# Two-layer transformer forward with mixture-of-experts and ternary feed-forward layers

A Trainium2 kernel in raw Bass, and a series of changes to it. Each change is traced through the code, then its result is given.

The kernel runs two transformer layers over T = 2048 tokens on one core, written as one instruction stream per engine with hand-placed semaphores. Layer one has causal attention in chunks of two heads and a top-2 expert layer whose weighted results `weighted_sums` adds into `acc`. Layer two has rotary attention on stacked bf16 parts, looped over `G1` groups of four heads, and a feed-forward layer with ternary weights and a squared ReLU. The tensor engine fills PSUM banks. The vector and scalar engines evacuate them, Pool supplies powers and residual adds, and counted waits order each reuse of a buffer.

## The inputs

The reference program's inputs, by name, type and shape:

~~~text
L0_attn_x: float32 [2, 1024, 128]
L0_attn_wq: float32 [1024, 128]
L0_attn_wk: float32 [1024, 128]
L0_attn_wv: float32 [1024, 128]
L0_attn_wo: float32 [128, 1024]
L0_ffn_router_w: float32 [128, 8]
L0_ffn_router_b: float32 [8]
L0_ffn_w1: float32 [8, 128, 256]
L0_ffn_b1: float32 [8, 256]
L0_ffn_w2: float32 [8, 256, 128]
L0_ffn_b2: float32 [8, 128]
L1_attn_qkv: float32 [384, 128]
L1_attn_wo: float32 [128, 128]
L1_ffn_fast_b: float32 [16, 16]
L1_ffn_w_fc: float32 [512, 128]
L1_ffn_w_proj: float32 [128, 512]
L1_ffn_u: float32 [512, 16]
L1_ffn_v: float32 [16, 128]
L1_ffn_gate: float32 []
~~~

## The kernel

This version passes the check below. Parts that the changes do not touch are left out, as marked.

~~~python
from contextlib import ExitStack
import numpy as np
import concourse.bass as bass
from concourse import mybir
F32 = mybir.dt.float32
BF16 = mybir.dt.bfloat16
U32 = mybir.dt.uint32
ALU = mybir.AluOpType
ACT = mybir.ActivationFunctionType
AX = mybir.AxisListType
P = 128
B, S, D = 2, 1024, 128
T = B * S
NT = T // P
ST = S // P
BANK = 512
TPB = BANK // P
NB = T // BANK
HEADS = 16
DH0 = 64
HPC = P // DH0
CH0 = HEADS // HPC
DH1 = D // HEADS
HPG = 4
G1 = HEADS // HPG
E, TOPK, F0 = 8, 2, 256
CAP = -(-T * TOPK * 5 // (E * 4))
FC0 = F0 // P
UNITS = FC0 * NB
F1 = 512
FC1 = F1 // P
RANK = 16
NPROB = 3
TBANKS = 3
QUEUED = 4
NMASK = 4
EPS = 1e-5
MASKED = -1e30
F32R = mybir.dt.float32r
PARTS = 3
STACK = PARTS * PARTS * DH1
KIB = 1024
REGION = 148
C_IDENT, C_CAUSAL, C_UPPER, C_IOTA, C_END = 0, 128, 256, 384, 392
# ... lines 45 to 52 left out
def rotary_table():
    inv = (1.0 / np.float32(10000.0) ** (np.arange(0, DH1, 2, dtype=np.float32) / np.float32(DH1))).astype(np.float32)
    angle = np.arange(S, dtype=np.float32)[None, :] * inv[:, None]
    cos, sin = np.cos(angle), np.sin(angle)
    cos8, sin8 = np.concatenate([cos, cos]), np.concatenate([-sin, sin])
    return np.ascontiguousarray(np.stack([np.tile(cos8, (HEADS, 1)), np.tile(sin8, (HEADS, 1))], 1), np.float32)
# ... lines 59 to 82 left out
    def project(self, step, b, u):
        self.add(step, "P", (b, u // 2, u % 2), ["act"] if u // 2 == 2 else ["act", "dve"])
    def add(self, step, what, args, engines):
        for e in engines:
            self.copied[e] += 1
        self.at_step[step].append(len(self.rounds))
        self.rounds.append((what, args, {e: self.copied[e] for e in engines}))
    def group(self, i):
        return i // self.heads
    def ends_group(self, i):
        return 0 <= i < self.n and self.items[i][2] == self.heads - 1
    def copies_until(self, step):
        last = {}
        for r in range(len(self.rounds)):
            if any(r in self.at_step[x] for x in range(step + 1)):
                last.update(self.rounds[r][2])
        return last
# ... lines 100 to 107 left out
def build(nc, x, w0, wo0, router_w, router_b, w1, b1, w2, b2, wl1, wo1, fast_bT, w_fc, w_proj, uT, v, gate,
          consts, rotary, out):
    with ExitStack() as ctx:
        def sb(name, shape, dt=F32):
            return ctx.enter_context(nc.sbuf_tensor(name, shape, dt))
        def sem(name):
            return ctx.enter_context(nc.semaphore(name))
        region_at = -(-nc.sbuf_base // 64) * 64
        sb("region", [P, (REGION * KIB + region_at - nc.sbuf_base) // 4 + 8])
        def at(kib, name, shape, dt=F32):
            return nc.alloc_sbuf_tensor_at(name, shape, dt, offset=region_at + kib * KIB)
# ... lines 119 to 140 left out
        QS = at(64, "QS", [P, B, HPG, S], BF16)
        KS = at(80, "KS", [P, B, HPG, S], BF16)
# ... lines 143 to 145 left out
        parts = at(136, "parts", [P, 2, PARTS, S], BF16)
        relu = at(0, "relu", [P, FC1, T])
        X = sb("X", [P, NT, D])
        xn = sb("xn", [P, NT, D])
        xnT = sb("xnT", [P, T])
        stats = sb("stats", [P, 2, NT, 6])
        mv = sb("mv", [P, 2, NT, 2])
        rstd = sb("rstd", [P, 2, NT])
        power = sb("power", [P, TPB])
        cst = sb("cst", [P, C_END])
        identb = sb("identb", [P, P], BF16)
        causalb = sb("causalb", [P, P], BF16)
        upperb = sb("upperb", [P, P], BF16)
        onesb = sb("onesb", [P, P], BF16)
        onesf = sb("onesf", [1, P])
        ident = cst[:, C_IDENT:C_IDENT + P]
        den = sb("den", [P, 4, HPG])
        rden = sb("rden", [P, 2, HPG])
        rdb = sb("rdb", [P, 2, P])
        rs = sb("rs", [P, 2, P])
        nmax = sb("nmax", [P, 4])
        scratch = sb("scratch", [1, 3])
        credit = sb("credit", [1, 2])
        m1 = sb("m1", [P, NT])
        idxf = sb("idxf", [P, NT, TOPK])
        gsum = sb("gsum", [P, NT])
        wcol = sb("wcol", [P, 2, NT])
        w0s = sb("w0s", [P, 3, P])
        wo0s = sb("wo0s", [P, CH0, D])
        rws = sb("rws", [P, E])
        rbs = sb("rbs", [1, E])
        w1s = sb("w1s", [P, 2, F0])
        w2s = sb("w2s", [P, 2, FC0, D])
        b1s = sb("b1s", [P, E, FC0])
# ... lines 180 to 186 left out
        gates = sb("gates", [RANK, 1])
        wfc = sb("wfc", [P, FC1, D])
        wpj = sb("wpj", [P, F1])
        wq_t = sb("wq_t", [P, 2, F1])
        wsc, half_up, half_down = (sb(n, [P, FC1 + 1]) for n in ("wsc", "half_up", "half_down"))
        lowA = sb("lowA", [RANK, D])
        w1e = wq_t[:, 0, :]
        w2e = wq_t[:, 1, :].rearrange("p (c d) -> p c d", c=FC1)
        split = nc.dram_tensor("split", (2, PARTS, D, T), BF16, kind="Internal").ap()
        pS = [ctx.enter_context(nc.psum_tensor(f"pS{i}", [P, 2 * BANK], F32)) for i in range(2)]
        pT = [ctx.enter_context(nc.psum_tensor(f"pT{i}", [P, BANK], F32)) for i in range(TBANKS)]
        pO = ctx.enter_context(nc.psum_tensor("pO", [P, BANK], F32))
# ... lines 199 to 211 left out
        x_added = [sem(f"x_added{k}") for k in range(5)]
        xn_ready = [sem(f"xn_ready{k}") for k in range(5)]
        tr_done = [sem(f"tr_done{k}") for k in range(5)]
        xnT_ready = [sem(f"xnT_ready{k}") for k in range(5)]
        y_done = [sem(f"y_done{k}") for k in range(5)]
        names = ["s", "mx", "z", "p", "t", "cp_act", "cp_dve", "rd1", "rd", "o", "rs", "n"]
        A = [{n: sem(f"a{k}_{n}") for n in names} for k in range(2)]
# ... lines 219 to 223 left out
        lg_done = sem("lg_done")
        r_ = sem("router_step")
        ex_ready = sem("ex_ready")
        rank_done = sem("rank_done")
        wgt_ready = sem("wgt_ready")
        wgT_done, wgT_ready = sem("wgT_done"), sem("wgT_ready")
        b2_done = sem("b2_done")
        wcol_ready = sem("wcol_ready")
        up_done, h_ready, down_done, added = sem("up_done"), sem("h_ready"), sem("down_done"), sem("added")
        q_d, q_p = sem("scales_ready"), sem("quant_step")
        lowA_done, lowA_ready = sem("lowA_done"), sem("lowA_ready")
        w1e_done, w2e_done, we_ready = sem("w1e_done"), sem("w2e_done"), sem("we_ready")
        fc_done, relu_ready, sq_pool, sq_dve = sem("fc_done"), sem("relu_ready"), sem("sq_pool"), sem("sq_dve")
        stored = sem("stored")
        L = [Attention(HPC, ["act", "dve"], True), Attention(HPG, ["act"], False)]
        first = Attention(HPC, ["act"], False)
        first.rounds, first.at_step, first.copied = [], [[]], {"act": 0, "dve": 0}
        for u in range(6):
            first.project(0, 0, u)
        AHEAD = [{"t": len(first.rounds), **first.copied}, {"t": 0, "act": 0, "dve": 0}]
        block = ctx.enter_context(nc.Block())
        @block.sync
        def _(sp):
            for j in range(NB):
                sp.dma_start(X[:, j * TPB:(j + 1) * TPB, :],
                             x[j * BANK:(j + 1) * BANK, :].rearrange("(n p) d -> p n d", p=P)).then_inc(ld_x, 16)
            sp.dma_start(cst[:, :], consts).then_inc(ld_c, 16)
            sp.dma_start(w0s[:, :, :], w0[0, :, :, :]).then_inc(ld_w0, 16)
# ... lines 252 to 268 left out
            sp.dma_start(w0s[:, :, :], w0[0, :, :, :]).then_inc(ld_w0, 16)
            sp.wait_ge(y_done[1], NB)
            sp.dma_start(cs[:, :, :], rotary).then_inc(ld_rot, 16)
            with sp.Fori(0, E // 2 - 1) as t:
                for e in range(2):
                    sp.wait_ge(up_done, (t * 2 + e) * UNITS + UNITS)
                    sp.dma_start(w1s[:, e, :], w1[bass.ds(t * 2 + 2 + e, 1), :, :].rearrange("o p f -> p (o f)")).then_inc(ld_w1[e], 16)
                    sp.wait_ge(down_done, (t * 2 + e) * NB + NB)
                    sp.dma_start(w2s[:, e, :, :], w2[bass.ds(t * 2 + 2 + e, 1), :, :].rearrange("o (c p) d -> p (o c) d", p=P)).then_inc(ld_w2[e], 16)
            def stacks(b, g):
                def heads(w, parts):
                    return split[w, parts, bass.ds(g * (HPG * DH1), HPG * DH1), b * S:(b + 1) * S]\
                        .rearrange("k (h d) s -> k d h s", h=HPG)
# ... lines 282 to 301 left out
            for j in range(NB):
                sp.wait_ge(x_added[4], j + 1)
                sp.dma_start(out[j * BANK:(j + 1) * BANK, :].rearrange("(n p) d -> p n d", p=P),
                             X[:, j * TPB:(j + 1) * TPB, :]).then_inc(stored, 16)
            sp.wait_ge(stored, 16 * NB)
        @block.gpsimd
        def _(pool):
            def powers(k):
                for what, j in stage_order(k):
                    if what == "y moments":
                        power_of(k, 0, j)
                    if what == "y norm":
                        t = slice(j * TPB, (j + 1) * TPB)
                        pool.wait_ge(yn_ready[k], j + 1)
                        pool.tensor_tensor(X[:, t, :], X[:, t, :], yn[:, j % 2, :, :], ALU.add).then_inc(x_added[k], 1)
                    if what == "x moments":
                        power_of(k, 1, j)
            def power_of(k, w, j):
                r = rstd[:, w, j * TPB:(j + 1) * TPB]
                pool.wait_ge(var[w][k], j + 1)
                pool.tensor_tensor(r, r, power[:, :], ALU.pow).then_inc(rst[w][k], 1)
            pool.memset(power[:, :], -0.5).then_inc(zeros_ready, 1)
            for j, counted in enumerate((A[0]["n"], A[1]["n"])):
                pool.memset(credit[:, j:j + 1], 0.0).then_inc(counted, 1)
            pool.wait_ge(zeros_ready, 1)
            powers(0)
            pool.memset(onesb[:, :], 1.0).then_inc(zeros_ready, 1)
            pool.memset(onesf[:, :], 1.0).then_inc(zeros_ready, 1)
            steps = [0]
            def link(i):
                steps[0] += 1
                i.then_inc(q_p, 1)
                pool.wait_ge(q_p, steps[0])
            def ternary(w, n, t0, t1):
                scale, up, down = wsc[:, n:n + 1], half_up[:, n:n + 1], half_down[:, n:n + 1]
                pool.tensor_scalar(t0, w, up, None, ALU.is_gt)
                link(pool.tensor_scalar(t1, w, down, None, ALU.is_lt))
                link(pool.tensor_tensor(t0, t0, t1, ALU.subtract))
                link(pool.tensor_tensor(t0, t0, w, ALU.subtract))
                link(pool.tensor_tensor(t0, t0, w, ALU.add))
                link(pool.tensor_scalar(w, t0, scale, None, ALU.mult))
            pool.wait_ge(q_d, 4)
            for f in range(FC1):
                ternary(wfc[:, f, :], f, wq_t[:, 0, 0:D], wq_t[:, 1, 0:D])
            ternary(wpj[:, :], FC1, wq_t[:, 0, :], wq_t[:, 1, :])
            powers(1)
            pool.wait_ge(y_done[1], NB)
            pool.wait_ge(rst[1][1], NB)
            pool.memset(QS[64:P, :, :, :], 0.0).then_inc(zeros_ready, 1)
            pool.memset(KS[64:P, :, :, :], 0.0).then_inc(zeros_ready, 1)
            pool.wait_ge(zeros_ready, 5)
            powers(2)
            pool.wait_ge(ld_rot, 16)
            for i in range(4):
                pool.wait_ge(proj1_copied, 4 * i + 4)
                pool.tensor_tensor(rot[:, 2 * i + 1, :], rot[:, 2 * i + 1, :], cs[:, 1, :], ALU.mult).then_inc(rope_sin, 1)
            pool.memset(Vz[:, :, :, :], 0.0).then_inc(vz_ready, 1)
            powers(3)
            for u in range(0, FC1 * NB, 2):
                f, j = u % FC1, u // FC1
                r = relu[:, f, j * BANK:(j + 1) * BANK]
                pool.wait_ge(relu_ready, u + 1)
                pool.tensor_tensor(r, r, r, ALU.mult).then_inc(sq_pool, 1)
            powers(4)
        @block.scalar
        def _(act):
            def copies_T(k):
                for j in range(NB):
                    act.wait_ge(tr_done[k], j + 1)
                    nc.scalar.copy(xnT[:, j * BANK:(j + 1) * BANK], bank[4 + j]).then_inc(xnT_ready[k], 1)
            def projected(a, args, p):
                b, what, j = args
                cols = slice(j * BANK, (j + 1) * BANK)
                if what == 0:
                    i = nc.scalar.mul(QTh[:, b, cols], p, DH0 ** -0.5)
                elif what == 1:
                    nc.scalar.copy(Kzh[0:DH0, b, 0, cols], p[0:DH0, :])
                    i = nc.scalar.copy(Kzh[DH0:P, b, 1, cols], p[DH0:P, :])
                else:
                    i = nc.scalar.copy(V0[:, b, j * TPB:(j + 1) * TPB, :], p)
                i.then_inc(a["cp_act"], 1)
            def attention(k, it):
                a, plan, ahead = A[k], L[k], AHEAD[k]
                PT = PT0 if k == 0 else PT1
                for i in range(plan.n + 2):
                    for r in plan.at_step[i]:
                        what, args, copies = plan.rounds[r]
                        if "act" not in copies:
                            continue
                        act.wait_ge(a["t"], it * plan.n_rounds + ahead["t"] + r + 1)
                        if what == "P":
                            projected(a, args, pT[r % TBANKS][:, :])
                            continue
                        item, k0, nk = args
                        h, g = plan.items[item][2], plan.group(item)
                        if g >= 2:
                            act.wait_ge(a["o"], it * plan.groups + g - 1)
                        nc.scalar.copy(PT[:, g % 2, h, k0 * P:(k0 + nk) * P], pT[r % TBANKS][:, 0:nk * P])\
                            .then_inc(a["cp_act"], 1)
                    if i < plan.n:
                        b, qt, h = plan.items[i]
                        n, g = (qt + 1) * P, plan.group(i)
                        if i >= NPROB:
                            act.wait_ge(a["t"], it * plan.n_rounds + ahead["t"] + plan.round_of[i - NPROB] + 1)
                        if g >= 4 and h == 0:
                            act.wait_ge(a["rd1"], it * plan.groups + g - 3)
                        act.wait_ge(a["mx"], it * plan.n + i + 1)
                        src, sign = (pS[i % 2], 1.0) if k == 0 else (Sm[:, i % NMASK, :], -1.0)
                        nc.scalar.activation(probs[:, i % NPROB, 0:n], src[:, 0:n], ACT.Exp,
                                             bias=nmax[:, i % 4:i % 4 + 1], scale=sign,
                                             accum_out=den[:, g % 4, h:h + 1]).then_inc(a["p"], 1)
# ... lines 413 to 420 left out
            act.wait_ge(w1e_done, 1)
            nc.scalar.copy(w1e[:, :], bank[5]).then_inc(we_ready, 1)
            act.wait_ge(w2e_done, 1)
            nc.scalar.copy(w2e[:, :, :], bank[6]).then_inc(we_ready, 1)
            copies_T(1)
            act.wait_ge(r_, 2)
# ... lines 427 to 435 left out
            for j in range(NB):
                act.wait_ge(wgT_done, j + 1)
                nc.scalar.copy(wgT[:, j * BANK:(j + 1) * BANK], bank[4 + j][0:E, :]).then_inc(wgT_ready, 1)
            with act.Fori(0, E // 2 - 1) as t:
                gelus(t * 2 + 1, 1)
# ... lines 441 to 443 left out
            def part(i, j):
# ... lines 445 to 448 left out
                else:
                    act.wait_ge(part_v, 2 * i + 1)
                nc.scalar.copy(parts[:, i % 2, j, :], rot[:, 2 * i, :]).then_inc(part_a, 1)
            for u in range(20):
                act.wait_ge(proj1, u + 1)
                if u < 16:
                    nc.scalar.copy(rot[:, u // 2, (u % 2) * BANK:(u % 2 + 1) * BANK], bank[u % 8]).then_inc(proj1_copied, 1)
                else:
                    nc.scalar.copy(V1[:, (u - 16) * TPB:(u - 15) * TPB, :], bank[u % 4]).then_inc(proj1_copied, 1)
                if u in (9, 11, 13, 15):
                    part((u - 9) // 4, (u - 9) // 2 % 2)
            for i in (2, 3):
                part(i, 0)
                part(i, 1)
                act.wait_ge(part_v, 2 * i + 2)
                act.wait_ge(part_a, 2 * i + 2)
                act.dma_start(split[i % 2, :, :, S:2 * S].rearrange("k p s -> p k s"), parts[:, i % 2, :, :])\
                    .then_inc(part_stored[i % 2], 16)
            act.wait_ge(part_stored[0], 32)
            act.wait_ge(part_stored[1], 32)
            with act.Fori(0, G1) as g:
                attention(1, g)
            copies_T(3)
            for u in range(FC1 * NB):
                f, j = u % FC1, u // FC1
                act.wait_ge(fc_done, u + 1)
                nc.scalar.activation(relu[:, f, j * BANK:(j + 1) * BANK], bank[4 + u % 4], ACT.Relu).then_inc(relu_ready, 1)
        @block.vector
        def _(dve):
            def moments(k, w, j, tile):
                for n in range(j * TPB, (j + 1) * TPB):
                    i = nc.vector.bn_stats(stats[:, w, n, :], tile(n))
                i.then_inc(st[w][k], 1)
                dve.wait_ge(st[w][k], 2 * j + 1)
                for n in range(j * TPB, (j + 1) * TPB):
                    i = nc.vector.bn_aggr(mv[:, w, n, :], stats[:, w, n, :])
                i.then_inc(st[w][k], 1)
                dve.wait_ge(st[w][k], 2 * j + 2)
                nc.vector.tensor_scalar_add(rstd[:, w, j * TPB:(j + 1) * TPB], mv[:, w, j * TPB:(j + 1) * TPB, 1], EPS)\
                    .then_inc(var[w][k], 1)
            def norm(k, w, j, tile, to, done):
                dve.wait_ge(rst[w][k], j + 1)
                for n in range(j * TPB, (j + 1) * TPB):
                    i = nc.vector.tensor_scalar(to(n), tile(n), mv[:, w, n, 0:1], rstd[:, w, n:n + 1],
                                                ALU.subtract, ALU.mult)
                i.then_inc(done, 1)
            def norm_stage(k, y, y_ready):
                for what, j in stage_order(k):
                    if what == "y moments":
                        y_ready(j)
                        moments(k, 0, j, y)
                    if what == "y norm":
                        if j >= 2:
                            dve.wait_ge(x_added[k], j - 1)
                        norm(k, 0, j, y, lambda n: yn[:, j % 2, n % TPB, :], yn_ready[k])
                    if what == "x moments":
                        if k > 0:
                            dve.wait_ge(x_added[k], j + 1)
                        else:
                            dve.wait_ge(ld_x, 16 * (j + 1))
                        moments(k, 1, j, lambda n: X[:, n, :])
                    if what == "x norm":
                        norm(k, 1, j, lambda n: X[:, n, :], lambda n: xn[:, n, :], xn_ready[k])
            def y_tile(n):
                return bank[n // TPB][:, (n % TPB) * P:(n % TPB + 1) * P]
# ... lines 514 to 523 left out
            def attention(k, it, put):
                a, plan, ahead = A[k], L[k], AHEAD[k]
                PT = PT0 if k == 0 else PT1
                def factors_out(g):
                    dve.wait_ge(a["o"], it * plan.groups + g + 1)
                    nc.vector.tensor_copy(rs[:, g % 2, :], pO[:, P:2 * P]).then_inc(a["rs"], 1)
                def outputs(g):
                    dve.wait_ge(a["rs"], it * plan.groups + g + 1)
                    nc.vector.tensor_tensor(put(*plan.order[g]), pO[:, 0:P], rs[:, g % 2, :], ALU.mult).then_inc(a["n"], 1)
                def reciprocals(g):
                    dve.wait_ge(a["p"], it * plan.n + (g + 1) * plan.heads)
                    nc.vector.reciprocal(rden[:, g % 2, 0:plan.heads], den[:, g % 4, 0:plan.heads]).then_inc(a["rd1"], 1)
# ... lines 536 to 543 left out
                def mask(i):
                    n = (plan.items[i][1] + 1) * P
                    dve.wait_ge(a["s"], it * plan.n + i + 1)
                    if i >= NMASK:
                        dve.wait_ge(a["p"], it * plan.n + i - NMASK + 1)
                    nc.vector.tensor_scalar(Zb[:, i % NMASK, 0:n], pS[i % 2][:, 0:n], 0.0, MASKED,
                                            ALU.is_equal, ALU.mult).then_inc(a["z"], 1)
                def maximum(i):
                    n = (plan.items[i][1] + 1) * P
                    if k == 0:
                        dve.wait_ge(a["s"], it * plan.n + i + 1)
                        if i >= 4:
                            dve.wait_ge(a["p"], it * plan.n + i - 3)
                        nc.vector.tensor_reduce(nmax[:, i % 4:i % 4 + 1], pS[i % 2][:, 0:n], AX.X, ALU.max,
                                                negate=True).then_inc(a["mx"], 1)
                    else:
                        dve.wait_ge(a["z"], it * plan.n + i + 1)
                        nc.vector.memset(scratch[:, 0:1], 0.0)
                        nc.vector.tensor_tensor_reduce(Sm[:, i % NMASK, 0:n], pS[i % 2][:, 0:n], Zb[:, i % NMASK, 0:n],
                                                       -(DH1 ** -0.5), 3e38, ALU.add, ALU.min,
                                                       nmax[:, i % 4:i % 4 + 1]).then_inc(a["mx"], 1)
                for i in range(plan.n + QUEUED + 2):
                    finished = plan.ends_group(i - QUEUED - 1)
                    summed = plan.ends_group(i - 2)
                    if finished:
                        factors_out(plan.group(i - QUEUED - 1))
                    if i < plan.n and k == 1:
                        mask(i)
                    if finished:
                        outputs(plan.group(i - QUEUED - 1))
# ... lines 574 to 607 left out
            nc.vector.tensor_reduce(wsc[:, 0:FC1], wfc[:, :, :], AX.X, ALU.add, apply_absolute_value=True)
            nc.vector.tensor_reduce(wsc[:, FC1:FC1 + 1], wpj[:, :], AX.X, ALU.add, apply_absolute_value=True).then_inc(q_d, 1)
            dve.wait_ge(q_d, 1)
            nc.vector.tensor_scalar(wsc[:, 0:FC1], wsc[:, 0:FC1], 1.0 / D, 1e-5, ALU.mult, ALU.max)
            nc.vector.tensor_scalar(wsc[:, FC1:FC1 + 1], wsc[:, FC1:FC1 + 1], 1.0 / F1, 1e-5, ALU.mult, ALU.max).then_inc(q_d, 1)
            dve.wait_ge(q_d, 2)
            nc.vector.tensor_scalar(half_up[:, :], wsc[:, :], 0.5, None, ALU.mult).then_inc(q_d, 1)
            nc.vector.tensor_scalar(half_down[:, :], wsc[:, :], -0.5, None, ALU.mult).then_inc(q_d, 1)
            with dve.Fori(0, CH0) as c:
                attention(0, c, lambda b, qt: attnT[:, b, bass.ds(c, 1), qt * P:(qt + 1) * P].rearrange("p o q -> p (o q)"))
            def y_ready(k):
                return lambda j: dve.wait_ge(y_done[k], j + 1)
# ... lines 620 to 647 left out
            nc.vector.tensor_copy(selb[:, :, :], sel0)
            nc.vector.tensor_tensor(wgt, sel0, ex, ALU.mult)
            nc.vector.memset(before[:, 0, :], 0.0).then_inc(r_, 1)
            for n in range(1, NT):
# ... lines 652 to 659 left out
            nc.vector.tensor_tensor(wgt, wgt, gsum[:, :].rearrange("p (n o) -> p n o", o=1).to_broadcast([P, NT, E]),
                                    ALU.mult).then_inc(r_, 1)
            dve.wait_ge(rank_done, 1)
            nc.vector.tensor_scalar(keep, bank[5][:, 0:NT * E].rearrange("p (n e) -> p n e", n=NT),
                                    float(CAP), None, ALU.is_lt).then_inc(r_, 1)
            dve.wait_ge(r_, 12 + NT)
            nc.vector.tensor_tensor(wgt, wgt, keep, ALU.mult).then_inc(wgt_ready, 1)
            dve.wait_ge(wgt_ready, 1)
            for j in range(NB):
                dve.wait_ge(b2_done, j + 1)
                nc.vector.tensor_copy(acc[:, j * TPB:(j + 1) * TPB, :], bank[4 + j].rearrange("p (n d) -> p n d", n=TPB))\
                    .then_inc(added, TPB)
            def weighted_sums(t, more):
                dve.wait_ge(added, t * (2 * NT) + NT)
                nc.vector.memset(scratch[:, 0:1], 0.0)
                for e in range(2):
                    nc.vector.tensor_copy(wcol[:, e, :], wgt[:, :, bass.ds(t * 2 + e, 1)].rearrange("p n o -> p (n o)"))\
                        .then_inc(wcol_ready, 1)
                for e in range(2):
                    if more:
                        dve.wait_ge(h_ready, (t * 2 + e) * UNITS + UNITS)
                        nc.vector.memset(scratch[:, 1 + e:2 + e], 0.0)
                        nc.vector.tensor_copy(b1e[:, e, :], b1s[:, bass.ds(t * 2 + 2 + e, 1), :].rearrange("p o f -> p (o f)"))\
                            .then_inc(b1_ready, 1)
                    dve.wait_ge(wcol_ready, t * 2 + 2)
                    for n in range(NT):
                        if n % TPB == 0:
                            dve.wait_ge(down_done, (t * 2 + e) * NB + n // TPB + 1)
                        nc.vector.scalar_tensor_tensor(acc[:, n, :], bank[4 + n // TPB][:, (n % TPB) * P:(n % TPB + 1) * P],
                                                       wcol[:, e, n:n + 1], acc[:, n, :], ALU.mult, ALU.add).then_inc(added, 1)
            with dve.Fori(0, E // 2 - 1) as t:
                weighted_sums(t, True)
            weighted_sums(E // 2 - 1, False)
            norm_stage(2, lambda n: acc[:, n, :], lambda j: dve.wait_ge(added, E * NT + (j + 1) * TPB))
            dve.wait_ge(ld_rot, 16)
            def left(i, j):
                to = rot[:, 2 * i, :] if j == 0 else parts[:, i % 2, 2, :]
                dve.wait_ge(part_a, 2 * i + j + 1)
                nc.vector.tensor_tensor(to, rot[:, 2 * i, :], parts[:, i % 2, j, :], ALU.subtract).then_inc(part_v, 1)
            for i in range(5):
                if i < 4:
                    dve.wait_ge(proj1_copied, 4 * i + 2)
                    nc.vector.tensor_tensor(rot[:, 2 * i, :], rot[:, 2 * i, :], cs[:, 0, :], ALU.mult).then_inc(rope, 1)
                if i >= 1:
                    left(i - 1, 0)
                if i < 4:
                    dve.wait_ge(rope, 2 * i + 1)
                    dve.wait_ge(rope_sin, i + 1)
                    nc.vector.tensor_tensor(rot[:, 2 * i, :], rot[:, 2 * i, :], rot[:, 2 * i + 1, :], ALU.add).then_inc(rope, 1)
                if i >= 1:
                    left(i - 1, 1)
            dve.wait_ge(proj1_copied, 20)
            dve.wait_ge(vz_ready, 1)
            with dve.Fori(0, G1) as g:
                dve.wait_ge(A[1]["n"], g * L[1].groups + 1)
                nc.vector.memset(scratch[:, 0:1], 0.0)
                nc.vector.tensor_copy(
                    Vz[:, :, :, :].rearrange("p b t (h w) -> p (b t) h w", h=HPG)[:, :, :, 0:DH1],
                    V1[:, :, bass.ds(g * (HPG * DH1), HPG * DH1)].rearrange("p t (h w) -> p t h w", h=HPG)).then_inc(vz_ready, 1)
                attention(1, g, lambda b, qt: attn1T[:, b, bass.ds(g, 1), qt * P:(qt + 1) * P].rearrange("p o q -> p (o q)"))
            norm_stage(3, y_tile, y_ready(3))
            for u in range(1, FC1 * NB, 2):
                f, j = u % FC1, u // FC1
                r = relu[:, f, j * BANK:(j + 1) * BANK]
                dve.wait_ge(relu_ready, u + 1)
                nc.vector.tensor_tensor(r, r, r, ALU.mult).then_inc(sq_dve, 1)
            norm_stage(4, y_tile, y_ready(4))
        @block.tensor
        def _(pe):
            def transposes(k):
                for n in range(NT):
                    if n % TPB == 0:
                        pe.wait_ge(xn_ready[k], n // TPB + 1)
                    i = nc.tensor.transpose(bank[4 + n // TPB][:, (n % TPB) * P:(n % TPB + 1) * P], xn[:, n, :], ident)
                    if n % TPB == TPB - 1:
                        i.then_inc(tr_done[k], 1)
            def project(args, p):
                b, what, j = args
                if what < 2:
                    return nc.tensor.matmul(p, w0s[:, what, :], xnT[:, b * S + j * BANK:b * S + (j + 1) * BANK],
                                            start=True, stop=True)
                for t in range(TPB):
                    col = b * S + j * BANK + t * P
                    m = nc.tensor.matmul(p[:, t * P:(t + 1) * P], xnT[:, col:col + P], w0s[:, 2, :],
                                         start=True, stop=True)
                return m
            def values(k, it, g, i):
                a, plan, ahead = A[k], L[k], AHEAD[k]
                w = P // plan.heads
                PT, V = (PT0, V0) if k == 0 else (PT1, Vz)
# ... lines 750 to 762 left out
            def attention(k, it):
                a, plan, ahead = A[k], L[k], AHEAD[k]
                for i in range(plan.n + QUEUED + 1):
                    if i < plan.n:
                        b, qt, h = plan.items[i]
                        q = slice(qt * P, (qt + 1) * P)
                        if k == 0 and i == plan.n // B:
                            for e2, done in plan.copies_until(i - QUEUED + 2).items():
                                pe.wait_ge(a["cp_" + e2], it * plan.copied[e2] + ahead[e2] + done)
                        if i >= 2:
                            pe.wait_ge(a["p"] if k == 0 else a["mx"], it * plan.n + i - 1)
                        if k == 1 and i % (plan.n // B) == 0:
                            pe.wait_ge(ld_stack[b], (it + 1) * (16 * 2 * PARTS * PARTS))
                        for c0 in range(0, qt + 1, TPB):
                            nk = min(TPB, qt + 1 - c0)
                            last = c0 + nk == qt + 1
                            keys = slice(c0 * P, (c0 + nk) * P)
                            if k == 0:
                                pairs = ((QTh[:, b, q], Kzh[:, b, h, keys]), (QTh[:, b, q], Kzl[:, b, h, keys]),
                                         (QTl[:, b, q], Kzh[:, b, h, keys]))
                            else:
                                pairs = ((QS[:, b, h, q], KS[:, b, h, keys]),)
                            for n, (lhs, rhs) in enumerate(pairs):
                                nc.tensor.matmul(pS[i % 2][:, keys], lhs, rhs, start=(n == 0),
                                                 stop=(n == len(pairs) - 1 and not last))
                        nc.tensor.matmul(pS[i % 2][:, q], identb[:, :], causalb[:, :],
                                         start=False, stop=True).then_inc(a["s"], 1)
                    if plan.ends_group(i - QUEUED):
                        values(k, it, plan.group(i - QUEUED), i)
                    if i < plan.n + 2:
                        if i >= 2:
                            pe.wait_ge(a["p"], it * plan.n + i - 1)
                        for r in plan.at_step[i]:
                            what, args, copies = plan.rounds[r]
                            if r >= TBANKS:
                                for e2, c2 in plan.rounds[r - TBANKS][2].items():
                                    pe.wait_ge(a["cp_" + e2], it * plan.copied[e2] + ahead[e2] + c2)
                            if what == "P":
                                if args == (0, 0, 0):
                                    pe.wait_ge(ld_w0, it * 16 + 32)
                                m = project(args, pT[r % TBANKS][:, :])
                            else:
                                item, k0, nk = args
                                for kt in range(nk):
                                    m = nc.tensor.transpose(pT[r % TBANKS][:, kt * P:(kt + 1) * P],
                                                            probs[:, item % NPROB, (k0 + kt) * P:(k0 + kt + 1) * P], ident)
                            m.then_inc(a["t"], 1)
            pe.wait_ge(const_ready, 1)
            transposes(0)
            pe.wait_ge(xnT_ready[0], NB)
            pe.wait_ge(ld_w0, 16)
            for r, (what, args, copies) in enumerate(first.rounds):
# ... lines 815 to 833 left out
            for e2 in ("act", "dve"):
                pe.wait_ge(A[0]["cp_" + e2], CH0 * L[0].copied[e2] + AHEAD[0][e2])
            nc.tensor.matmul(bank[4][0:RANK, 0:D], fbs[:, :], vs[:, :], start=True, stop=True).then_inc(lowA_done, 1)
            pe.wait_ge(q_p, 5 * (FC1 + 1))
            for f in range(FC1):
                m = nc.tensor.transpose(bank[6][:, f * P:(f + 1) * P], wpj[:, f * P:(f + 1) * P], ident)
# ... lines 840 to 847 left out
            pe.wait_ge(zeros_ready, 3)
            pe.wait_ge(xnT_ready[1], NB)
            for n in range(NT):
                nc.tensor.matmul(bank[4][:, n * E:(n + 1) * E], xnT[:, n * P:(n + 1) * P], rws[:, :],
                                 start=(n == 0), stop=False, skip_group_check=True)
            nc.tensor.matmul(bank[4][:, 0:NT * E], onesf[:, :], rbs[:, :].rearrange("o (n e) -> o n e", n=1).to_broadcast([1, NT, E]),
                             start=False, stop=True, skip_group_check=True).then_inc(lg_done, 1)
            def up(e, buf, first=False):
                pe.wait_ge(ld_w1[buf], (e - buf) * 8 + 16)
                for u in range(UNITS):
                    f, j = u % FC0, u // FC0
                    if not first or u >= 4:
                        pe.wait_ge(h_ready, e * UNITS + u - 3)
                    nc.tensor.matmul(bank[u % 4], w1s[:, buf, f * P:(f + 1) * P], xnT[:, j * BANK:(j + 1) * BANK],
                                     start=True, stop=True).then_inc(up_done, 1)
            def down(e, buf):
                pe.wait_ge(ld_w2[buf], (e - buf) * 8 + 16)
# ... lines 865 to 877 left out
            nc.tensor.matmul(bank[5][:, 0:NT * E], upperb[:, :], selb[:, :, :], start=True, stop=False)
            nc.tensor.matmul(bank[5][:, 0:NT * E], onesb[:, :], beforeb[:, :, :], start=False, stop=True).then_inc(rank_done, 1)
            pe.wait_ge(wgt_ready, 1)
            for n in range(NT):
# ... lines 882 to 899 left out
            transposes(2)
            pe.wait_ge(xnT_ready[2], NB)
            for u in range(16):
                b, what, j = u // 8, (u % 8) // 2, u % 2
                if u >= 8:
                    pe.wait_ge(proj1_copied, u - 7)
                nc.tensor.matmul(bank[u % 8], wl1s[:, what, :], xnT[:, b * S + j * BANK:b * S + (j + 1) * BANK],
                                 start=True, stop=True).then_inc(proj1, 1)
            for u in range(4):
                pe.wait_ge(proj1_copied, 8 + u + 1)
                for t in range(TPB):
                    m = nc.tensor.matmul(bank[u % 8][:, t * P:(t + 1) * P], xnT[:, (u * TPB + t) * P:(u * TPB + t + 1) * P],
                                         wl1s[:, 4, :], start=True, stop=True)
                m.then_inc(proj1, 1)
            pe.wait_ge(proj1_copied, 20)
            with pe.Fori(0, G1) as g:
                pe.wait_ge(A[1]["n"], g * L[1].groups + 1)
                pe.wait_ge(vz_ready, g + 2)
                attention(1, g)
            pe.wait_ge(A[1]["n"], G1 * L[1].groups + 1)
            for n in range(NT):
                for g in range(G1):
                    m = nc.tensor.matmul(bank[n // TPB][:, (n % TPB) * P:(n % TPB + 1) * P],
                                         attn1T[:, n // ST, g, (n % ST) * P:(n % ST + 1) * P], wo1s[:, g, :],
                                         start=(g == 0), stop=(g == G1 - 1))
                if n % TPB == TPB - 1:
                    m.then_inc(y_done[3], 1)
            transposes(3)
            pe.wait_ge(xnT_ready[3], NB)
            for u in range(FC1 * NB):
                f, j = u % FC1, u // FC1
                if u >= 4:
                    pe.wait_ge(relu_ready, u - 3)
                nc.tensor.matmul(bank[4 + u % 4], w1e[:, f * P:(f + 1) * P], xnT[:, j * BANK:(j + 1) * BANK],
                                 start=True, stop=True).then_inc(fc_done, 1)
            for n in range(NT):
                if n % TPB == 0:
                    pe.wait_ge(sq_pool, FC1 // 2 * (n // TPB + 1))
                    pe.wait_ge(sq_dve, FC1 // 2 * (n // TPB + 1))
                for f in range(FC1):
                    m = nc.tensor.matmul(bank[n // TPB][:, (n % TPB) * P:(n % TPB + 1) * P],
                                         relu[:, f, n * P:(n + 1) * P], w2e[:, f, :],
                                         start=(f == 0), stop=(f == FC1 - 1))
                if n % TPB == TPB - 1:
                    m.then_inc(y_done[4], 1)
def kernel(L0_attn_x, L0_attn_wq, L0_attn_wk, L0_attn_wv, L0_attn_wo, L0_ffn_router_w, L0_ffn_router_b, L0_ffn_w1,
           L0_ffn_b1, L0_ffn_w2, L0_ffn_b2, L1_attn_qkv, L1_attn_wo, L1_ffn_fast_b, L1_ffn_w_fc, L1_ffn_w_proj,
           L1_ffn_u, L1_ffn_v, L1_ffn_gate):
    import concourse.bacc as bacc
    from concourse.bass_utils import run_bass_kernel_spmd
    f = lambda a: np.ascontiguousarray(a)
    w0 = np.stack([np.asarray(w).reshape(CH0, P, D).transpose(0, 2, 1) for w in (L0_attn_wq, L0_attn_wk, L0_attn_wv)], 2)
    qkv = np.asarray(L1_attn_qkv).reshape(3, HEADS, DH1, D)
    swap = (np.arange(DH1) + DH1 // 2) % DH1
    wl1 = np.stack([qkv[0], qkv[0][:, swap], qkv[1], qkv[1][:, swap], qkv[2]]).reshape(5, D, D).transpose(2, 0, 1)
    wo1 = np.zeros((HPG, P // HPG, G1, D), np.asarray(L1_attn_wo).dtype)
    wo1[:, 0:DH1] = np.asarray(L1_attn_wo).T.reshape(G1, HPG, DH1, D).transpose(1, 2, 0, 3)
    arrays = {
        "x": f(np.asarray(L0_attn_x).reshape(T, D)), "w0": f(w0), "wo0": f(np.asarray(L0_attn_wo).T),
        "router_w": f(L0_ffn_router_w), "router_b": f(np.asarray(L0_ffn_router_b).reshape(1, E)),
        "w1": f(L0_ffn_w1), "b1": f(np.asarray(L0_ffn_b1).reshape(E, FC0, P).transpose(2, 0, 1)),
        "w2": f(L0_ffn_w2), "b2": f(L0_ffn_b2),
        "wl1": f(wl1), "wo1": f(wo1.reshape(P, G1, D)), "fast_bT": f(np.asarray(L1_ffn_fast_b).T),
        "w_fc": f(L1_ffn_w_fc), "w_proj": f(L1_ffn_w_proj), "uT": f(np.asarray(L1_ffn_u).T), "v": f(L1_ffn_v),
        "gate": f(np.asarray(L1_ffn_gate).reshape(1, 1)), "consts": constant_table(), "rotary": rotary_table(),
    }
    nc = bacc.Bacc("TRN2", target_bir_lowering=False, num_devices=1)
    args = [nc.dram_tensor(f"in_{n}", a.shape, mybir.dt.from_np(a.dtype), kind="ExternalInput").ap() for n, a in arrays.items()]
    out = nc.dram_tensor("out", (T, D), F32, kind="ExternalOutput").ap()
    build(nc, *args, out)
    r = run_bass_kernel_spmd(nc, [{f"in_{n}": a for n, a in arrays.items()}], core_ids=[0])
    return r.results[0]["out"].reshape(B, S, D)
~~~

## The check

Each version is built for the chip and then run in the instruction-level simulator with its race detector on. The run must end, and the outputs must be finite and agree with the reference within bounds. A version can fail by a data race (a PSUM bank conflict among them), a semaphore race, a deadlock, NaN or inf, wrong values, a read of memory that it has not written, or a refusal by the build. The simulator fills memory that was never written with NaN and refuses most reads of bytes that still belong to an earlier tile.

## Change 1, to the kernel above

~~~diff
--- before.py
+++ after.py
@@ -558,7 +558,7 @@
                                                 negate=True).then_inc(a["mx"], 1)
                     else:
                         dve.wait_ge(a["z"], it * plan.n + i + 1)
-                        nc.vector.memset(scratch[:, 0:1], 0.0)
+                        nc.vector.memset(scratch[:, :], 0.0)
                         nc.vector.tensor_tensor_reduce(Sm[:, i % NMASK, 0:n], pS[i % 2][:, 0:n], Zb[:, i % NMASK, 0:n],
                                                        -(DH1 ** -0.5), 3e38, ALU.add, ALU.min,
                                                        nmax[:, i % 4:i % 4 + 1]).then_inc(a["mx"], 1)
~~~

The memset of `scratch` ahead of `tensor_tensor_reduce` in the vector engine's `maximum`, on the path for the second attention layer, now writes all three elements rather than the first alone. Two things are to be checked: whether each earlier write of `scratch[:, 1:3]` in `weighted_sums` is complete before this memset, and whether the wait on `a["z"]` orders it after the previous `maximum`'s memset.

With `more` true, `weighted_sums` queues `nc.vector.memset(scratch[:, 1 + e:2 + e], 0.0)` and behind it NT = 16 `scalar_tensor_tensor` operations with `.then_inc(added, 1)`. The `acc` copies raise `added` to 4 × 4 = 16 and each trip adds 32, so trip 2 ends at 112. `weighted_sums(E // 2 - 1, False)` opens with a wait for 3 × 32 + 16 = 112. The Trainium skill's PSUM page calls the VectorE queue strict FIFO and puts engine-attached increments at completion, so those writes are finished before layer two's attention.

In step i the queue takes `mask(i)`, whose increment of `a["z"]` brings the count `it * plan.n + i + 1` that `maximum(i)` awaits before its memset. `maximum(i - 1)` stands ahead of `mask(i)`, so the count shows its memset complete. For i = 0, `mask(0)` stands behind the `G1` loop's memset, which waits on `A[1]["n"]` for the previous trip's last `outputs`. These memsets already share element 0; elements 1 and 2 travel in the same instruction behind the same wait.

Verdict: it passes the check.

Result: the version passed the check.

## Change 2, to the kernel above

~~~diff
--- before.py
+++ after.py
@@ -712,7 +712,7 @@
             dve.wait_ge(vz_ready, 1)
             with dve.Fori(0, G1) as g:
                 dve.wait_ge(A[1]["n"], g * L[1].groups + 1)
-                nc.vector.memset(scratch[:, 0:1], 0.0)
+                nc.vector.memset(scratch[:, :], 0.0)
                 nc.vector.tensor_copy(
                     Vz[:, :, :, :].rearrange("p b t (h w) -> p (b t) h w", h=HPG)[:, :, :, 0:DH1],
                     V1[:, :, bass.ds(g * (HPG * DH1), HPG * DH1)].rearrange("p t (h w) -> p t h w", h=HPG)).then_inc(vz_ready, 1)
~~~

The memset of `scratch` at the head of the vector engine's loop over `G1`, ahead of the copy into `Vz`, now covers all three elements instead of the first. Two things are to be checked: whether the wait on `A[1]["n"]` orders this memset after the last `scratch` write in `maximum`, and whether the `weighted_sums` writes of `scratch[:, 1:3]` are complete before it.

`outputs` adds one to `A[1]["n"]` per group and Pool's `credit` memset adds one, so from the second trip on `g * L[1].groups + 1` needs the previous trip's last `outputs`. That group's `values` stands at step `plan.n + 3` of the tensor engine's loop. Step `plan.n + 1` has by then waited for `a["p"]` at `it * plan.n + plan.n`. Each `Exp` counted there waited for `a["mx"]`, which `maximum` increments behind its memset, so every earlier trip's write is complete. Within a trip, `maximum(0)` waits on `a["z"]` for `mask(0)`, queued behind the new memset.

At g = 0 the credit alone meets the wait. `weighted_sums` follows each memset of `scratch[:, 1 + e:2 + e]` with 16 increments of `added`; 16 from the copies and 32 per trip make 112 after three trips, which the fourth call awaits. Its own memset of element 0 precedes two `wcol` copies, and it waits for `wcol_ready` at 8, which includes both. The VectorE queue is strict FIFO, so all three elements are settled.

Verdict: it passes the check.

Result: the version passed the check.

## Change 3, on top of change 1

~~~diff
--- before.py
+++ after.py
@@ -558,7 +558,7 @@
                                                 negate=True).then_inc(a["mx"], 1)
                     else:
                         dve.wait_ge(a["z"], it * plan.n + i + 1)
-                        nc.vector.memset(scratch[:, :], 0.0)
+                        nc.vector.memset(scratch[:, 0:1], 0.0)
                         nc.vector.tensor_tensor_reduce(Sm[:, i % NMASK, 0:n], pS[i % 2][:, 0:n], Zb[:, i % NMASK, 0:n],
                                                        -(DH1 ** -0.5), 3e38, ALU.add, ALU.min,
                                                        nmax[:, i % 4:i % 4 + 1]).then_inc(a["mx"], 1)
@@ -678,7 +678,7 @@
                 for e in range(2):
                     if more:
                         dve.wait_ge(h_ready, (t * 2 + e) * UNITS + UNITS)
-                        nc.vector.memset(scratch[:, 1 + e:2 + e], 0.0)
+                        nc.vector.memset(scratch[:, :], 0.0)
                         nc.vector.tensor_copy(b1e[:, e, :], b1s[:, bass.ds(t * 2 + 2 + e, 1), :].rearrange("p o f -> p (o f)"))\
                             .then_inc(b1_ready, 1)
                     dve.wait_ge(wcol_ready, t * 2 + 2)
~~~

The memset in `maximum` returns to `scratch[:, 0:1]`, and the memset before the `b1e` copy in `weighted_sums` now writes all of `scratch` instead of element `1 + e`. Two things are to be checked: whether a wait orders the opening memset of `scratch[:, 0:1]` before the full one at `e` = 0, and whether the full memsets at `e` = 0 and `e` = 1 are ordered.

In the first trip `dve.wait_ge(added, t * (2 * NT) + NT)` asks for 16, the four `acc` copies at `TPB` = 4 each. The memset of `scratch[:, 0:1]` is queued next and carries no increment; the first counts behind it are those of the two `wcol` copies on `wcol_ready`. At e = 0 the engine waits only for `h_ready` at `UNITS` = 8, then writes all of `scratch`. The wait on `wcol_ready` stands below that write. Completed vector work is thus shown only through the last `acc` copy, one instruction short of the opening memset, and element 0 is written twice with no wait between the two that covers the first write. This is a data race.

Between the full memsets at e = 0 and e = 1 stand waits on `wcol_ready`, `down_done` and `h_ready`. The engine's own later counts, `b1_ready` and `added`, are not awaited there. That second overlap lies further down the queue, so the first is met first. Both memsets write 0.0, so a chip would hold the same bytes; only the detector's rule is broken.

Verdict: it fails with a data race.

Result: the version failed with a data race.

~~~text
RaceCondition: Single-core race (core 0)
WRITE(scratch) without proper synchronization with prior op WRITE(scratch) which is DVE instruction #1308, but this WRITE is only synchronized with DVE instructions through #1307.
Prior Instruction I-3001 : DVE Memset wait:S[added]>=R[DVE_tmp_2998] out=[dt.float32@scratch_set:[[3, 1], [1, 1]]] mode=Const constant=0 
Current Instruction I-3023 : DVE Memset wait:S[h_ready]>=R[DVE_tmp_3020] out=[dt.float32@scratch_set:[[3, 1], [1, 3]]] mode=Const constant=0 
~~~

## Change 4, to the kernel above

~~~diff
--- before.py
+++ after.py
@@ -233,7 +233,7 @@
         q_d, q_p = sem("scales_ready"), sem("quant_step")
         lowA_done, lowA_ready = sem("lowA_done"), sem("lowA_ready")
         w1e_done, w2e_done, we_ready = sem("w1e_done"), sem("w2e_done"), sem("we_ready")
-        fc_done, relu_ready, sq_pool, sq_dve = sem("fc_done"), sem("relu_ready"), sem("sq_pool"), sem("sq_dve")
+        fc_done, relu_ready, sq_ready = sem("fc_done"), sem("relu_ready"), sem("sq_ready")
         stored = sem("stored")
         L = [Attention(HPC, ["act", "dve"], True), Attention(HPG, ["act"], False)]
         first = Attention(HPC, ["act"], False)
@@ -357,11 +357,6 @@
                 pool.tensor_tensor(rot[:, 2 * i + 1, :], rot[:, 2 * i + 1, :], cs[:, 1, :], ALU.mult).then_inc(rope_sin, 1)
             pool.memset(Vz[:, :, :, :], 0.0).then_inc(vz_ready, 1)
             powers(3)
-            for u in range(0, FC1 * NB, 2):
-                f, j = u % FC1, u // FC1
-                r = relu[:, f, j * BANK:(j + 1) * BANK]
-                pool.wait_ge(relu_ready, u + 1)
-                pool.tensor_tensor(r, r, r, ALU.mult).then_inc(sq_pool, 1)
             powers(4)
         @block.scalar
         def _(act):
@@ -468,11 +463,18 @@
             act.wait_ge(part_stored[1], 32)
             with act.Fori(0, G1) as g:
                 attention(1, g)
-            copies_T(3)
-            for u in range(FC1 * NB):
-                f, j = u % FC1, u // FC1
-                act.wait_ge(fc_done, u + 1)
-                nc.scalar.activation(relu[:, f, j * BANK:(j + 1) * BANK], bank[4 + u % 4], ACT.Relu).then_inc(relu_ready, 1)
+            for j in range(NB):
+                act.wait_ge(tr_done[3], j + 1)
+                nc.scalar.copy(xnT[:, j * BANK:(j + 1) * BANK], bank[4 + j % 2]).then_inc(xnT_ready[3], 1)
+                for f in range(FC1 + 1):
+                    if f < FC1:
+                        u = j * FC1 + f
+                        act.wait_ge(fc_done, u + 1)
+                        nc.scalar.activation(relu[:, f, j * BANK:(j + 1) * BANK], bank[6 + f % 2], ACT.Relu).then_inc(relu_ready, 1)
+                    if f >= 1:
+                        r = relu[:, f - 1, j * BANK:(j + 1) * BANK]
+                        act.wait_ge(relu_ready, j * FC1 + f)
+                        nc.scalar.activation(r, r, ACT.Square).then_inc(sq_ready, 1)
         @block.vector
         def _(dve):
             def moments(k, w, j, tile):
@@ -718,11 +720,6 @@
                     V1[:, :, bass.ds(g * (HPG * DH1), HPG * DH1)].rearrange("p t (h w) -> p t h w", h=HPG)).then_inc(vz_ready, 1)
                 attention(1, g, lambda b, qt: attn1T[:, b, bass.ds(g, 1), qt * P:(qt + 1) * P].rearrange("p o q -> p (o q)"))
             norm_stage(3, y_tile, y_ready(3))
-            for u in range(1, FC1 * NB, 2):
-                f, j = u % FC1, u // FC1
-                r = relu[:, f, j * BANK:(j + 1) * BANK]
-                dve.wait_ge(relu_ready, u + 1)
-                nc.vector.tensor_tensor(r, r, r, ALU.mult).then_inc(sq_dve, 1)
             norm_stage(4, y_tile, y_ready(4))
         @block.tensor
         def _(pe):
@@ -924,24 +921,30 @@
                                          start=(g == 0), stop=(g == G1 - 1))
                 if n % TPB == TPB - 1:
                     m.then_inc(y_done[3], 1)
-            transposes(3)
-            pe.wait_ge(xnT_ready[3], NB)
-            for u in range(FC1 * NB):
-                f, j = u % FC1, u // FC1
-                if u >= 4:
-                    pe.wait_ge(relu_ready, u - 3)
-                nc.tensor.matmul(bank[4 + u % 4], w1e[:, f * P:(f + 1) * P], xnT[:, j * BANK:(j + 1) * BANK],
-                                 start=True, stop=True).then_inc(fc_done, 1)
-            for n in range(NT):
-                if n % TPB == 0:
-                    pe.wait_ge(sq_pool, FC1 // 2 * (n // TPB + 1))
-                    pe.wait_ge(sq_dve, FC1 // 2 * (n // TPB + 1))
-                for f in range(FC1):
-                    m = nc.tensor.matmul(bank[n // TPB][:, (n % TPB) * P:(n % TPB + 1) * P],
-                                         relu[:, f, n * P:(n + 1) * P], w2e[:, f, :],
-                                         start=(f == 0), stop=(f == FC1 - 1))
-                if n % TPB == TPB - 1:
+            for j in range(NB + 1):
+                if j < NB:
+                    pe.wait_ge(xn_ready[3], j + 1)
+                    if j >= 2:
+                        pe.wait_ge(xnT_ready[3], j - 1)
+                    for t in range(TPB):
+                        m = nc.tensor.transpose(bank[4 + j % 2][:, t * P:(t + 1) * P], xn[:, j * TPB + t, :], ident)
+                    m.then_inc(tr_done[3], 1)
+                if j >= 1:
+                    pe.wait_ge(sq_ready, j * FC1)
+                    for t in range(TPB):
+                        n = (j - 1) * TPB + t
+                        for f in range(FC1):
+                            m = nc.tensor.matmul(bank[j - 1][:, t * P:(t + 1) * P], relu[:, f, n * P:(n + 1) * P], w2e[:, f, :],
+                                                 start=(f == 0), stop=(f == FC1 - 1))
                     m.then_inc(y_done[4], 1)
+                if j < NB:
+                    pe.wait_ge(xnT_ready[3], j + 1)
+                    for f in range(FC1):
+                        u = j * FC1 + f
+                        if u >= 2:
+                            pe.wait_ge(relu_ready, u - 1)
+                        nc.tensor.matmul(bank[6 + f % 2], w1e[:, f * P:(f + 1) * P], xnT[:, j * BANK:(j + 1) * BANK],
+                                         start=True, stop=True).then_inc(fc_done, 1)
 def kernel(L0_attn_x, L0_attn_wq, L0_attn_wk, L0_attn_wv, L0_attn_wo, L0_ffn_router_w, L0_ffn_router_b, L0_ffn_w1,
            L0_ffn_b1, L0_ffn_w2, L0_ffn_b2, L1_attn_qkv, L1_attn_wo, L1_ffn_fast_b, L1_ffn_w_fc, L1_ffn_w_proj,
            L1_ffn_u, L1_ffn_v, L1_ffn_gate):
~~~

The last feed-forward layer is pipelined per block of `BANK` tokens, and its squares move from the Pool and vector engines to the scalar engine under `sq_ready`. Two things are to be checked: whether `norm_stage(3)` has finished reading `bank[j - 1]` before the down projection overwrites it, and whether the `relu_ready` waits keep each `bank[6 + f % 2]` intact until its activation has read it.

`y_tile` finds attention output block j - 1 in `bank[j - 1]`. `norm_stage(3)` reads it for its moments, then in the norm that increments `yn_ready[3]`. Pool awaits that before `x_added[3]`, the vector engine awaits `x_added[3]` before the second moments, and the norm after those increments `xn_ready[3]`. The tensor engine waited for `xn_ready[3]` at j in pass j - 1, so every read of `bank[j - 1]` is over when pass j writes it. `sq_ready` at `j * FC1` = 4j covers four squares for each of j blocks.

`FC1` = 4 makes f % 2 equal u % 2, so matmul u reuses the bank of u - 2. `pe.wait_ge(relu_ready, u - 1)` demands activations 0 to u - 2, one increment each on ScalarE's strict FIFO queue (the Trainium skill, PSUM page). The transposes alternate two banks, and pass j waits for `xnT_ready[3]` at j - 1, the copy of block j - 2. No circle forms: the squares awaited in pass j need no matmul later than block j - 1's, issued a pass earlier.

Verdict: it passes the check.

Result: the version passed the check.
